# A change to a kernel

A Trainium2 kernel in raw Bass. Each change is traced through the code before it is run; then its result is given, and at the end why.

## The inputs

From the reference program:

~~~python
kernel_name = 'mk_hybrid_d1_jaxref_r8_90fca9'
~~~

The reference program's inputs, by name, type and shape:

~~~text
L0_attn_a_x: float32 [4, 1024, 128]
L0_attn_a_omega_proj_w: float32 [2016, 128]
L0_attn_a_omega_proj_b: float32 [2016]
L0_attn_a_omega_out_w: float32 [128, 64]
L0_attn_a_omega_out_b: float32 [128]
L0_attn_a_vq_proj_in_w: float32 [64, 128]
L0_attn_a_vq_proj_in_b: float32 [64]
L0_attn_a_vq_proj_out_w: float32 [128, 64]
L0_attn_a_vq_proj_out_b: float32 [128]
L0_attn_a_codebook: float32 [32, 64]
L0_attn_a_omega_mix: float32 []
L0_attn_a_vq_mix: float32 []
L0_attn_a_norm_w: float32 [128]
L0_attn_b_Wq: float32 [16, 8, 128]
L0_attn_b_bq: float32 [16, 8]
L0_attn_b_Wk: float32 [16, 8, 128]
L0_attn_b_bk: float32 [16, 8]
L0_attn_b_Wv: float32 [16, 8, 128]
L0_attn_b_bv: float32 [16, 8]
L0_attn_b_Wo: float32 [128, 128]
L0_attn_b_bo: float32 [128]
L0_ffn_router_w: float32 [8, 128]
L0_ffn_w1: float32 [8, 128, 256]
L0_ffn_w2: float32 [8, 256, 128]
~~~

## The kernel

This version passes the check below. Parts that the changes do not touch are left out, as marked.

~~~python
from contextlib import ExitStack
import concourse.bass as bass
from concourse import mybir
ALU = mybir.AluOpType
ACT = mybir.ActivationFunctionType
AX = mybir.AxisListType
F32 = mybir.dt.float32
F32R = mybir.dt.float32r
I32 = mybir.dt.int32
U32 = mybir.dt.uint32
SP, PE = mybir.EngineType.SP, mybir.EngineType.PE
P = 128
B, L, D = 4, 1024, 128
TPB = L // P
BLK = 512
NBLK = B * L // BLK
TPK = BLK // P
LNA = 4
RMS_GROUPS = ((0, 2), (2, 2), (4, 2), (6, 2))
OD = 64
VD, VC = 64, 32
E, HID = 8, 256
CH = HID // P
H, DH = 16, 8
HG = 4
NG = H // HG
# ... lines 27 to 29 left out
LN_EPS, RMS_EPS, NORM_EPS = 1e-5, 1e-6, 1e-12
RSQRT_MAGIC = 1597463007.0
OMEGA_HALF = OD * OD // 2
C_ID, C_NMQ, C_NMK, C_IOTA, C_ONE, C_END = 0, 128, 129, 130, 162, 163
# ... lines 34 to 103 left out
def hybrid_layer(nc, a, out):
    AR, DR = bank_order()
    ctx = ExitStack()
    with ctx:
        def sb(name, shape, dt=F32):
            return ctx.enter_context(nc.sbuf_tensor(name, shape, dt))
# ... lines 110 to 121 left out
        SC = sb("SC", [P, 4096])
        VH = sb("VH", [P, 2048])
        Vg = sb("Vg", [P, 2, TPB, HG, RB])
# ... lines 125 to 131 left out
        woT = sb("woT", [P, D])
# ... lines 133 to 136 left out
        cbb = sb("cbb", [P, D])
        small = sb("small", [P, 64])
        ones = sb("ones", [P, P])
        ones_r = sb("ones_r", [P, P], F32R)
        crow_r = sb("crow_r", [P, B * D], F32R)
        hb = sb("hb", [P, TPK, D])
        hbs = sb("hbs", [P, B, TPB, D])
        tri = sb("tri", [P, P])
        ident = cst[:, C_ID:C_ID + P]
# ... lines 146 to 158 left out
        hbA = w2f.rearrange("p (r t d) -> p r t d", r=LNA, d=D)
        par_buf = (VH[:], w2f)
# ... lines 161 to 176 left out
        xs = [nc.dram_tensor(f"xs{b}", (RT * P, D), F32, kind="Internal").ap() for b in range(B)]
        yd = [nc.dram_tensor(f"yd{b}", (RT * P, D), F32, kind="Internal").ap() for b in range(B)]
        wqf = Vg[:].rearrange("p a t j r -> p (a t j r)")[:, 0:2 * NG * P]
        st = sb("st", [P, LNA * TPK, 6])
        mv = sb("mv", [P, LNA * TPK, 2])
# ... lines 182 to 187 stand in the diff
        hsum = sb("hsum", [P, NBLK])
        hm = sb("hm", [P, B])
        lgT = sb("lgT", [E, BLK])
        lgb = sb("lgb", [P, TPB, E])
# ... lines 192 to 218 left out
        Ub = vgf[0:OD, 1024:1280].rearrange("p (b j) -> p b j", b=B)
        Nn = SC[0:OD, 1024:1280].rearrange("p (b j) -> p b j", b=B)
        Wout = vgf[0:OD, 1280:1408]
        Wouth = vgf[0:OD, 1408:1536]
# ... lines 223 to 225 left out
        code = vgf[0:VC, 1728:1792]
        coden = vgf[0:VC, 1792:1856]
# ... lines 228 to 231 left out
        row = lgT[0:1, :].rearrange("p (k d) -> p k d", k=4)
        cbrow = vgf[0:1, 1920:2048]
# ... lines 234 to 240 left out
        ssn = sb("ssn", [VC, 2])
# ... lines 242 to 250 left out
        bvc = sb("bvc", [P, 1])
        mix = small[:, 0:1]
        vqm = small[:, 1:2]
        six = ps("six", [P, 6, BLK])
        big, s1 = six[:, 0:4], six[:, 4:6]
        sm = six[:, 2:6].rearrange("p (r a) n -> p r (a n)", a=2)
        acc = ps("acc", [P, BLK])
        misc = ps("misc", [P, BLK])
# ... lines 259 to 266 stand in the diff
            "vq_ready", "crow_done", "crow_ready", "mg_ready", "cb_ready", "cbr_done", "cbr_taken", "cbb_done",
            "cbb_ready", "a2_done", "a2_sq", "t_ready", "x1_ready",
            "empty_ready", "emptied0", "emptied1", "emptied2", "emptied3", "tri_ready", "tri_step", "rows_ready", "rows_turned", "rows_stored",
            "lgs_done", "d2_ready", "ed2_ready", "both_ready", "rank_done", "dest_ready", "tw_ready",
# ... lines 271 to 274 left out
            "act_filled", "act_taken", "max_filled", "max_taken", "pv_done", "acc_stored",
            "qkp_done", "qkp_taken", "qk_split", "high_masked", "mx_ready", "pool_step", "mx_merged", "q_shifted", "qs_ready",
            "ot_done", "o_normed", "obt_done", "obt_stored", "wo_done", "x_added", "x_biased",
            "vg_ready", "out_stored", "mx_zeroed")}
# ... lines 279 to 284 stand in the diff
            return sum(LN_BLOCKS[1:kind]) + n + 1
        def sparse_index(f, b):
            return B * f + b
        def beside_index(f, b):
# ... lines 289 to 297 left out
        def ln_beside(kind, n):
            return sum(("ln", k, m) not in AR for k in range(kind + 1) for m in range(LN_BLOCKS[k])
                       if (k, m) <= (kind, n))
        def h_turned(kind, n):
            if ("ln", kind, n) in AR:
                return G_("act_filled"), AR["ln", kind, n] + 1
            return G_("lnt_done"), ln_beside(kind, n)
        def h_copied(kind, n):
            if ("ln", kind, n) in AR:
                return G_("act_taken"), AR["ln", kind, n] + 1
            return G_("ht_ready"), ln_beside(kind, n)
# ... lines 309 to 314 left out
        def bank_a1(n):
            return misc[:] if n % 2 == 0 else acc[:]
        def bank_a2(n):
            return six[:, n, :] if n < 6 else acc[:] if n == 6 else six[:, 3, :]
        line_bank, unit_bank = s1[:, 0, :], big[:, 2, :]
        def result_bank(n):
            return big[:, 3, :] if n % 2 else acc[:]
        def rows_bank(f, b):
            return six[:, 3, :] if f and b < 3 else misc[:]
        def route_bank(f, b):
            return six[:, 0, :] if f == 0 and b == 0 else s1[:, 1, :]
# ... lines 326 to 340 left out
        def _(sp):
            xv = a["x"].rearrange("b (p i) d -> p b (i d)", p=P)
            for b in range(B):
                sp.dma_start(x[:, b * L:(b + 1) * L], xv[:, b, :]).then_inc(x_loaded[b], 16)
                if b == 0:
                    sp.dma_start(cst[:], a["cst"]).then_inc(G_("cst_loaded"), 16)
            sp.dma_start(w_om, a["w_om"]).then_inc(G_("wom_loaded"), 16)
            for dst, src in ((Wout, a["woutT"]), (wpi, a["wpiT"]), (wpo, a["wpoT"]), (code, a["cb"]),
                             (row[0:1, 0, :], a["bpo"]), (row[0:1, 1, :], a["bout"]), (row[0:1, 2, :], a["bo"]),
                             (bpc[:], a["bpi"].rearrange("a n -> n a")), (bpb, a["bpi"].broadcast_to([B, VD])),
                             (mix, a["mix"].broadcast_to([P, 1])), (vqm, a["vqm"].broadcast_to([P, 1])),
                             (nwb[:], a["nw"].broadcast_to([P, D])), (bvc[:], a["bv"].rearrange("a n -> n a"))):
                sp.dma_start(dst, src).then_inc(G_("vq_loaded"), 16)
            for dst, src in ((wqf[:, 0:NG * P], a["wqs"]), (wqf[:, NG * P:2 * NG * P], a["wks"]),
                             (rwf[:], a["rwT"])):
                sp.dma_start(dst, src).then_inc(G_("wqk_loaded"), 16)
# ... lines 357 to 367 stand in the diff
                             ).then_inc(G_(f"emptied{b}"), 16)
            sp.wait_ge(G_("empty_ready"), 1)
            empty_lines(0)
            for hv in range(2):
                sp.wait_ge(G_("par_taken"), 4 * (hv + 1))
                for b in range(B):
                    sp.dma_start(Ub[hv * 32:(hv + 1) * 32, b, :],
                                 par_buf[hv][b:b + 1, :].rearrange("o (i j) -> o i j", j=OD)
                                 ).then_inc(G_("ub_loaded"), 16)
            sp.wait_ge(G_("ub_loaded"), 32 * B)
            sp.dma_start(w1s[:].rearrange("p (e h) -> p e h", e=E),
                         a["w1"].rearrange("e d h -> d e h")).then_inc(G_("w1_loaded"), 16)
            sp.dma_start(w2s[:], a["w2"].rearrange("e (c h) d -> h (e c) d", c=CH)).then_inc(G_("w2_loaded"), 16)
            for b in range(1, B):
                empty_lines(b)
            def load_lines(f, b):
                n = sparse_index(f, b)
                sp.wait_ge(G_(f"sent{b}"), 16 * SEND * (f + 1))
                if n >= 2:
                    sp.wait_ge(G_("lines_turned"), RGROUPS * (n - 1))
                for g in range(RGROUPS):
                    if n:
                        sp.wait_ge(G_(f"line{g}"), 16 * n)
                    if f and b == 0 and g == 0:
                        sp.wait_ge(G_("act_filled"), AR["exp", STEP1 - STEPS - 1, HG - 1] + 1)
                    if f and b == 0 and g == 4:
                        sp.wait_ge(G_("act_filled"), len(AR))
                    t = slice(TG * g, min(RT, TG * (g + 1)))
                    sp.dma_start(lines_in[b][:, t, :], xs[b].rearrange("(r p) d -> p r d", p=P)[:, t, :]
                                 ).then_inc(G_(f"line{g}"), 16)
            def keep_lines(f, b, g):
                n = RGROUPS * sparse_index(f, b) + g
                sp.wait_ge(G_("yg_stored"), n + 1)
                t = slice(TG * g, min(RT, TG * (g + 1)))
                sp.dma_start(yd[b].rearrange("(r p) d -> p r d", p=P)[:, t, :],
# ... lines 403 to 405 left out
            def store(b, u):
                sp.dma_start(ov[:, ds(b, 1), u, :], x[:, ds(b * L + u * BLK, BLK)]
# ... lines 408 to 416 left out
            for b in range(B):
                for u in range(2):
                    sp.wait_ge(G_("mixed"), mixed_count(1, b, u))
                    store(b, u)
            sp.wait_ge(G_("out_stored"), 16 * NBLK)
        @block.gpsimd
        def _(pl):
            pl.memset(ones[:], 1.0).then_inc(G_("fills_done"), 1)
            pl.memset(empty, 0.0).then_inc(G_("empty_ready"), 1)
            pl.wait_ge(G_("fills_done"), 1)
            pl.tensor_copy(ones_r[:], ones[:]).then_inc(G_("fills_done"), 1)
            pl.wait_ge(G_("cst_loaded"), 16)
            pl.wait_ge(G_("wqk_loaded"), 48)
# ... lines 430 to 465 left out
            def residual_add(n):
                pl.wait_ge(G_("t_ready"), n + 1)
                pl.tensor_tensor(x[:, n * BLK:(n + 1) * BLK], x[:, n * BLK:(n + 1) * BLK], tA[:, n % 2, :],
                                 ALU.add).then_inc(G_("x1_ready"), 1)
            def low_part(kind, n):
                pl.wait_ge(*h_copied(kind, n))
                pl.tensor_tensor(hTl[:, ds((n % 4) * BLK, BLK)], hf_block(n), hTh[:, ds((n % 4) * BLK, BLK)]
                                 .bitcast(F32), ALU.subtract).then_inc(G_("hlo_ready"), 1)
            def hf_block(n):
                return VH[:, ds(1024 + (n % 2) * BLK, BLK)]
            def early_rows(f, b):
                pl.wait_ge(G_("scale_ready"), 1)
                for c in range(TPB):
                    ins = pl.tensor_scalar(hbs[:, b, c, :], x[:, b * L + c * D:b * L + (c + 1) * D],
                                           mv[:, c, 0:1], rs[:, c:c + 1], ALU.subtract, ALU.mult)
# ... lines 481 to 483 left out
            for s, (hi, lo) in enumerate(((wqh, wql), (wkh, wkl))):
                pl.tensor_copy(hi[:], wq4[:, s]).then_inc(G_("wqk_split"), 1)
                pl.wait_ge(G_("wqk_split"), 2 * s + 1)
                pl.tensor_tensor(lo[:], wq4[:, s], hi[:].bitcast(F32), ALU.subtract).then_inc(G_("wqk_split"), 1)
# ... lines 488 to 490 left out
            for n in range(6, NBLK):
# ... lines 492 to 498 left out
            fetch_batch(0, 0)
            send(0, 3)
            fetch_start(0, 1)
# ... lines 502 to 508 stand in the diff
            def group_values(g):
                v = Vst.rearrange("p (t h d) -> p t h d", t=TPB, d=DH)[:, :, HG * g:HG * (g + 1), :]
                pl.tensor_tensor(Vg[:, g % 2, :, :, 0:DH], v, one.broadcast_to([P, TPB, HG, DH]), ALU.mult).then_inc(G_("vg_ready"), 1)
            def split_out(G, task):
# ... lines 513 to 518 left out
                pl.tensor_tensor(tr[:, task % 2, :], qf[:, task % 2, :], mask.broadcast_to([P, BLK]), ALU.mult
                                 ).then_inc(G_("high_masked"), 1)
                pl.wait_ge(G_("high_masked"), 4 * G + task + 1)
                pl.tensor_tensor(dst, qf[:, task % 2, :], tr[:, task % 2, :].bitcast(F32), ALU.add
# ... lines 523 to 525 left out
            def mix_results(b, u, k):
                pl.wait_ge(G_(f"back{b}{u}"), 16 * TPB)
                pl.wait_ge(G_("weights_ready"), b - 1)
                half = slice(TPK * u, TPK * (u + 1))
                y = lines_back[b][:, k, half, :]
                xh = x[:, ds(b * L + u * BLK, BLK)].rearrange("p (i d) -> p i d", d=D)
                mixing(pl.tensor_tensor(y, y, pw[:, b, k, half].rearrange("p (i o) -> p i o", o=1)
                                        .broadcast_to([P, TPK, D]), ALU.mult))
                ins = pl.tensor_tensor(xh, xh, y, ALU.add)
# ... lines 535 to 538 left out
            def minus_max(G, half):
# ... lines 540 to 543 left out
                link(pl.tensor_scalar(mh[:, :, :, 24].bitcast(F32R), mxc[:], -1.0, None, ALU.mult))
                link(pl.tensor_tensor(mxr[:], mxc[:], mh[:, :, :, 24], ALU.add))
                pl.tensor_scalar(mh[:, :, :, 25], mxr[:], -1.0, None, ALU.mult).then_inc(G_("mx_ready"), 1)
            def shift_queries(G, half):
                pl.wait_ge(*act_taken("turn", G, half))
                qh = Q[:, G % NG, half * BLK:(half + 1) * BLK]
                pl.tensor_tensor(qh, turned[:], qh.bitcast(F32), ALU.add).then_inc(G_("q_shifted"), 1)
# ... lines 551 to 604 left out
            for G in range(GROUPS):
# ... lines 606 to 640 left out
                if G == 0:
                    for i in range(6, TPB):
                        fetch(0, 3, i)
                    pl.wait_ge(G_("cbb_ready"), 1)
# ... lines 645 to 659 left out
        def _(act):
            def ht_out(kind, n, guard=None):
                act.wait_ge(*h_turned(kind, n))
                if guard is not None:
                    act.wait_ge(*guard)
                ring = ("ln", kind, n) in AR
                bank = act_banks[AR["ln", kind, n] % ACT_BANKS] if ring else misc[:]
# ... lines 667 to 676 stand in the diff
                    act.wait_ge(G_("a2_sq"), n)
                for i in range(TPK):
                    ins = act.activation(sqA[:, i * D:(i + 1) * D], bank_a2(n)[:, i * P:(i + 1) * P], ACT.Square,
                                         accum_out=ssq[:, n * TPK + i:n * TPK + i + 1])
                ins.then_inc(G_("a2_sq"), 1)
            bqs = small[:, 8:8 + NG]
            def proj_out(G, task):
# ... lines 684 to 687 left out
                bias = bqs[:, g:g + 1] if q else bqk[:, NG + g:NG + g + 1]
                if G == 0:
                    act.wait_ge(G_("qkp_done"), task + 1)
                    bank = misc[:]
                else:
                    bank = taken_bank("proj", G, task)
                act.activation(qf[:, q, :], bank, ACT.Identity, bias=bias, scale=DH ** -0.5 if q else 1.0
                               ).then_inc(G_("act_taken" if G else "qkp_taken"), 1)
            def lo_free(kind, n):
                return G_("hlo_ready"), low_count(kind, n) - 2
            def rows_out(f, b, u):
# ... lines 699 to 701 left out
                act.activation(hfs[:, u * BLK:(u + 1) * BLK], rows_bank(f, b), ACT.Copy).then_inc(G_("rows_stored"), 1)
# ... lines 703 to 705 left out
            def lines_out(f, b, g):
# ... lines 707 to 711 left out
                act.activation(hTs[:, n % 2, 0:w], line_bank[:, 0:w], ACT.Copy).then_inc(G_("lines_stored"), 1)
            def result_out(f, b, g):
# ... lines 714 to 718 left out
                act.activation(ys[:, n % 3, 0:w], result_bank(n)[:, 0:w], ACT.Copy).then_inc(G_("yg_stored"), 1)
# ... lines 720 to 743 left out
                        ht_out(2, (s - 33) // 3)
                    elif not f and s in (41, 43, 45, 46):
                        proj_out(0, (41, 43, 45, 46).index(s))
                result_out(f, B - 1, RGROUPS - 1)
# ... lines 748 to 753 stand in the diff
                second_weight(0, 0)
                for u in range(2):
                    rows_out(0, 1, u)
                second_weight(0, 1)
                act.wait_ge(G_("attw_loaded"), 64)
                act.activation(bqs, bqk[:, 0:NG], ACT.Copy, scale=DH ** -0.5).then_inc(G_("qs_ready"), 1)
                act.wait_ge(G_("qs_ready"), 1)
                act.wait_ge(G_("ub_loaded"), 32 * B)
# ... lines 762 to 766 left out
            def attention_end(e):
                if e in (2, 3):
                    act.wait_ge(G_("obt_done"), e - 1)
                    act.activation(oT2[:, (e - 2) * BLK:(e - 1) * BLK], misc[:], ACT.Copy).then_inc(G_("obt_stored"), 1)
# ... lines 771 to 775 left out
            def side_task(s):
# ... lines 777 to 779 left out
                if task[0] == "v":
                    if task[1] >= 2 and task[1] % 2 == 0:
                        act.wait_ge(G_("vg_ready"), 2 * task[1])
                    act.activation(Vst[:, (task[1] % 2) * BLK:(task[1] % 2 + 1) * BLK], taken_bank(*task), ACT.Copy
# ... lines 784 to 786 left out
                elif task[0] == "route":
                    act.activation(hfe[:, task[2] * BLK:(task[2] + 1) * BLK], taken_bank(*task), ACT.Copy
                                   ).then_inc(G_("act_taken"), 1)
                elif task[0] == "turn":
                    if 2 * task[1] + task[2]:
                        act.wait_ge(G_("q_shifted"), 2 * task[1] + task[2])
                    act.activation(turned[:], taken_bank(*task), ACT.Copy).then_inc(G_("act_taken"), 1)
                elif task[0] == "rows":
                    act.activation(oT2[:, task[2] * BLK:(task[2] + 1) * BLK], taken_bank(*task), ACT.Copy
# ... lines 796 to 798 left out
            def acc_out(i):
# ... lines 800 to 802 left out
                act.activation(accS, acc[:], ACT.Copy).then_inc(G_("acc_stored"), 1)
# ... lines 804 to 824 left out
        def _(dve):
            link = Chain(dve, G_("dve_step"))
            def rsqrt_guess(v, y):
                yi = y.bitcast(I32)
                link(dve.tensor_scalar(yi, v.bitcast(I32), 1, None, ALU.arith_shift_right))
                link(dve.tensor_scalar(yi, yi, -1.0, RSQRT_MAGIC, ALU.mult, ALU.add))
            def rsqrt_turn(v, y, t):
                link(dve.tensor_tensor(t, y, y, ALU.mult))
                link(dve.scalar_tensor_tensor(out=t, in0=t, scalar=-0.5, in1=v, op0=ALU.mult, op1=ALU.mult))
                link(dve.scalar_tensor_tensor(out=y, in0=t, scalar=1.5, in1=y, op0=ALU.add, op1=ALU.mult))
            def rsqrt(v, y, t):
# ... lines 836 to 852 stand in the diff
                    ins = dve.tensor_scalar(dst[:, i, :], x[:, ds(n * BLK + i * D, D)], mean[:, c, 0:1],
                                            scale[:, c:c + 1], ALU.subtract, ALU.mult)
                ins.then_inc(G_("h_ready"), 1)
# ... lines 856 to 869 stand in the diff
                return ap.broadcast_to([ap.shape[0], B, D])
# ... lines 871 to 908 stand in the diff
            link(dve.tensor_tensor(v4n[:], v4[:], v4[:], ALU.mult))
            link(dve.reduce_sum(ssn[0:B, 1:2], v4n[:], AX.X))
            rsqrt(ssn[:], rsn[:], ntn[:])
# ... lines 912 to 937 stand in the diff
            link(dve.tensor_tensor(crowf[0:1], s1[0:1, 0, :].rearrange("p (b d) -> p b d", b=B),
                                   over_b(row[0:1, 0:1, :]), ALU.add))
            link(dve.scalar_tensor_tensor(out=crowf[0:1], in0=crowf[0:1], scalar=vqm[0:1, :],
# ... lines 941 to 946 stand in the diff
            link(dve.tensor_copy(crowr[0:1].rearrange("p (b d) -> p b d", b=B), crowf[0:1]))
            dve.tensor_tensor(crowr[32:33].rearrange("p (b d) -> p b d", b=B), crowf[0:1],
                              crowr[0:1].bitcast(F32).rearrange("p (b d) -> p b d", b=B), ALU.subtract
                              ).then_inc(G_("crow_ready"), 1)
            for s in range(3):
                dve.wait_ge(G_("om_done"), s + 1)
                z = acc[0:OD, :].rearrange("p (b d) -> p b d", b=B)
                y = Mg[0:OD]
                if s == 0:
                    dve.scalar_tensor_tensor(out=y, in0=z, scalar=1.0 / 6.0, in1=over_b(Wouth.rearrange(
                        "p (o d) -> p o d", o=1)), op0=ALU.mult, op1=ALU.add).then_inc(G_("om_taken"), 1)
                elif s == 1:
                    dve.tensor_tensor(y, z, over_b(Wout.rearrange("p (o d) -> p o d", o=1)), ALU.add
                                      ).then_inc(G_("om_taken"), 1)
                else:
                    link(dve.tensor_tensor(y, z, over_b(Wout.rearrange("p (o d) -> p o d", o=1)), ALU.add))
            dve.scalar_tensor_tensor(out=Mg[0:OD], in0=Mg[0:OD], scalar=mix[0:OD, :], in1=over_b(idb[0:OD]),
                                     op0=ALU.mult, op1=ALU.add).then_inc(G_("mg_ready"), 1)
            def rms_norm(n, blocks):
                tiles = blocks * TPK
                dve.wait_ge(G_("a2_sq"), n + blocks)
                link(dve.tensor_scalar(ve[:, 0:tiles], ssq[:, n * TPK:n * TPK + tiles], 1.0 / D, RMS_EPS,
                                       ALU.mult, ALU.add))
                ln_rsqrt(tiles)
                for k in range(blocks):
                    if n + k >= 2:
                        dve.wait_ge(G_("x1_ready"), n + k - 1)
                    for i in range(TPK):
                        c = k * TPK + i
                        ins = dve.scalar_tensor_tensor(out=tA[:, k % 2, i * D:(i + 1) * D],
                                                       in0=bank_a2(n + k)[:, i * D:(i + 1) * D],
                                                       scalar=rs[:, c:c + 1], in1=nwb[:], op0=ALU.mult, op1=ALU.mult)
                    ins.then_inc(G_("t_ready"), 1)
            def rows_stats(b, u):
                for i in range(TPK):
                    c = TPK * u + i
                    ins = dve.bn_stats(st[:, c, :], x[:, b * L + c * D:b * L + (c + 1) * D])
                return ins
            def rows_spread(mean=mv[:, 0:TPB]):
                link(dve.memset(pad[:], 0.0))
                for c in range(TPB):
                    ins = dve.bn_aggr(mean[:, c, :], st[:, c, :])
                link(ins)
                link(dve.tensor_scalar(ve[:, 0:TPB], mean[:, :, 1], LN_EPS, None, ALU.add))
            def rows_scale():
                rows_spread()
                ln_rsqrt(TPB)
# ... lines 994 to 1010 left out
            def largest_two():
# ... lines 1012 to 1014 left out
                dve.tensor_tensor(d2[:], m8b[:, :, 1], m8b[:, :, 0], ALU.subtract).then_inc(G_("d2_ready"), 1)
# ... lines 1016 to 1160 left out
            def norm_pieces(b, i):
                if i == 0:
                    dve.wait_ge(G_("mixed"), mixed_count(0, b, 1))
                tiles = slice(TPB * b, TPB * (b + 1))
# ... lines 1165 to 1178 left out
            def attention_end(e):
                if e == 0:
                    dve.wait_ge(G_("ot_done"), 1)
                    normalise(8 * B - 1, misc[:]).then_inc(G_("o_normed"), 1)
                elif e in (3, 4):
                    dve.wait_ge(G_("wo_done"), e - 2)
                    add_output(B - 1, e - 3, misc[:]).then_inc(G_("x_added"), 1)
# ... lines 1186 to 1188 left out
            def maxima(s, i):
                t, th = divmod((s + AHEAD) % STEPS, 2)
                dst = mxp[:, th, t, 0:HG:HG - 1] if i else mxp[:, th, t, 1:HG - 1]
                dve.reduce_max(dst, taken_slot("max", s, i).rearrange("p (a n) -> p a n", a=2),
                               AX.X).then_inc(G_("max_taken"), 1)
# ... lines 1194 to 1229 left out
            def early_step(b, g, kk):
                if g == 1 and kk in (1, 4, 8, 9, 11, 15):
# ... lines 1232 to 1234 left out
                    scale_piece(b, k, mv[:, 0:TPB], rs[:, 0:TPB])
# ... lines 1236 to 1246 left out
                elif g == 3 and kk == 9:
                    dve.wait_ge(*max_taken("rank", b))
                    link(dve.tensor_scalar(tilesi[:], rankS[:, TPB * E:], float(P - 1), None, ALU.add))
                    link(dve.tensor_scalar(tilesi[:], tilesi[:], 7, None, ALU.arith_shift_right))
                    dve.tensor_copy(tilesf[:], tilesi[:]).then_inc(G_("tiles_ready"), 1)
            for s in range(STEP0, STEP1):
# ... lines 1253 to 1262 left out
                if 0 <= G < GROUPS - NG and g < 2 and kk == 6:
                    ln_norm(2, 2 * b + 2 + g)
                if (G, kk) in late_stats:
                    late, k = late_stats[G, kk]
                    dve.wait_ge(G_("pool_mixed"), 2 * late - 2)
                    tiles = slice(TPB * late, TPB * (late + 1))
                    scale_piece(late, k, mv2[:, tiles], rs2[:, tiles])
# ... lines 1270 to 1273 left out
            experts(1)
            for b in range(2, B):
                for u in range(2):
                    add_results(1, b, u)
# ... lines 1278 to 1284 stand in the diff
            pe.wait_ge(G_("cst_loaded"), 16)
# ... lines 1286 to 1303 stand in the diff
            pe.wait_ge(G_("wom_loaded"), 16)
            def omega_params(c):
                if c >= 4:
                    pe.wait_ge(G_("par_taken"), c - 3)
                pe.matmul(big[0:B, c % 4, :], hm[:], w_om[:, c * BLK:(c + 1) * BLK], start=True, stop=True
                          ).then_inc(G_("par_done"), 1)
            for c in range(4):
                omega_params(c)
            pe.wait_ge(G_("cn_ready"), 1)
            pe.transpose(s1[0:VD, 1, 0:VC], coden, ident[0:VC, 0:VC])
            pe.transpose(s1[0:VD, 1, VC:VC + B], v4n[:], ident[0:B, 0:B]).then_inc(G_("cnt_done"), 1)
            omega_params(4)
            omega_params(5)
            pe.wait_ge(G_("cnt_taken"), 1)
            pe.matmul(s1[0:B, 1, 64:64 + VC], vnT[:], cnT[:], start=True, stop=True).then_inc(G_("vsc_done"), 1)
            omega_params(6)
            omega_params(7)
            pe.wait_ge(G_("oh_ready"), 1)
            pe.transpose(s1[0:VC, 1, 128:128 + B], oh[:], ident[0:B, 0:B]).then_inc(G_("oht_done"), 1)
            pe.wait_ge(G_("oht_taken"), 1)
            pe.matmul(s1[0:VD, 1, 160:160 + B], code, ohT[:], start=True, stop=True).then_inc(G_("code_done"), 1)
            pe.wait_ge(G_("vq_ready"), 1)
            for b in range(B):
                ins = pe.matmul(s1[0:1, 0, b * D:(b + 1) * D], vqT[:, b:b + 1], wpo, start=True, stop=True)
            ins.then_inc(G_("crow_done"), 1)
            pe.wait_ge(G_("ub_loaded"), 32 * B)
            pe.wait_ge(G_("ht_ready"), NBLK)
            for b in range(B):
                ins = pe.transpose(misc[0:OD, b * OD:(b + 1) * OD], Ub[:, b, :], ident[0:OD, 0:OD])
            ins.then_inc(G_("ubt_done"), 1)
            def second_offset(n):
                pe.matmul(bank_a2(n).rearrange("p (t d) -> p t d", d=D), ones_r[:],
                          crowr[:, ds(n // 2 * D, D)].rearrange("p (o d) -> p o d", o=1).broadcast_to([P, TPK, D]),
                          start=True, stop=False, skip_group_check=True)
            pe.wait_ge(G_("fills_done"), 2)
            pe.wait_ge(G_("nn_ready"), 1)
            for s in range(3):
                if s:
                    pe.wait_ge(G_("om_taken"), s)
                for b in range(B):
                    ins = pe.matmul(acc[0:OD, b * D:(b + 1) * D], Nn[:, b, :], Wout if s == 0 else Mg[0:OD, b, :],
# ... lines 1345 to 1440 left out
            def lines_result(f, b, q):
# ... lines 1442 to 1448 left out
                for r in range(2 * q, min(RT, 2 * q + 2)):
                    for c in range(CH):
                        at = (r % 2 * CH + c) * P
# ... lines 1452 to 1455 left out
            def experts(f):
# ... lines 1457 to 1459 left out
                for s in range(PAIRS * B):
# ... lines 1461 to 1479 left out
                    if not f and s in (33, 36):
                        if s == 36:
                            pe.wait_ge(*h_copied(2, 0))
                        ln_transpose(2, (s - 33) // 3, misc[:]).then_inc(G_("lnt_done"), 1)
                    elif not f and s in (41, 43, 45, 46):
# ... lines 1485 to 1488 left out
                        if task % 2 == 0:
                            pe.wait_ge(G_("hlo_ready"), low_count(2, task // 2))
                        if task:
                            pe.wait_ge(G_("qkp_taken"), task)
                        project(0, task, misc[:]).then_inc(G_("qkp_done"), 1)
                units_turned(f, B - 1, PAIRS - 1)
                for q in (PAIRS - 2, PAIRS - 1):
                    lines_result(f, B - 1, q)
# ... lines 1497 to 1502 stand in the diff
                batch_router(0, 0)
                second_rows(NBLK - 1)
                batch_rank(0, 0)
# ... lines 1506 to 1522 left out
            def attention_end(e):
                if e == 0:
                    pe.wait_ge(G_("acc_stored"), 8 * B)
                    turn_output(misc[:]).then_inc(G_("ot_done"), 1)
                elif e == 1:
                    pe.wait_ge(G_("o_normed"), 1)
                    output_transpose(0, misc[:]).then_inc(G_("obt_done"), 1)
                elif e == 2:
                    pe.wait_ge(G_("obt_stored"), 1)
                    output_transpose(1, misc[:]).then_inc(G_("obt_done"), 1)
                elif e == 3:
                    pe.wait_ge(G_("obt_stored"), 2)
                    output_times_wo(0, misc[:]).then_inc(G_("wo_done"), 1)
                elif e == 4:
                    pe.wait_ge(G_("x_added"), 1)
                    output_times_wo(1, misc[:]).then_inc(G_("wo_done"), 1)
# ... lines 1539 to 1612 left out
            def fill_for_act(s):
# ... lines 1614 to 1621 left out
                elif task[0] == "proj":
                    if task[2] in (0, 2) and task[1] % NG == 0:
                        pe.wait_ge(G_("hlo_ready"), low_count(2, 2 * (task[1] // NG) + task[2] // 2))
# ... lines 1625 to 1740 left out
~~~

## The check

Each version is built for the chip and then run in the instruction-level simulator with its race detector on. The run must end, and the outputs must be finite and agree with the reference within bounds. A version can fail by a data race, a semaphore race, a deadlock, NaN or inf, wrong values, a read of memory that it has not written, or a refusal by the build. The simulator fills memory that was never written with NaN and refuses most reads of bytes that still belong to an earlier tile.

## Change 1, to the kernel above

~~~diff
--- before.py
+++ after.py
@@ -182,6 +182,9 @@
         ve = sb("ve", [P, LNA * TPK])
         rs = sb("rs", [P, LNA * TPK])
         mv2 = sb("mv2", [P, NBLK * TPK, 2])
+        nms = sb("nms", [P, NBLK * TPK])
+        om_bias = sb("om_bias", [OD, OD])
+        om_skew = sb("om_skew", [OD, OD])
         rs2 = sb("rs2", [P, NBLK * TPK])
         nt = sb("nt", [P, LNA * TPK])
         ssq = sb("ssq", [P, NBLK * TPK])
@@ -259,8 +262,8 @@
         act_banks = (six[:, 0, :], six[:, 1, :], misc[:])
         S = {n: sem(n) for n in (
             "x0_loaded", "x1_loaded", "x2_loaded", "x3_loaded", "cst_loaded", "w1_loaded", "w2_loaded",
-            "wom_loaded", "vq_loaded", "attw_loaded", "wqk_loaded", "ub_loaded", "bu0_loaded", "bu1_loaded",
-            "dve_step", "h_ready", "lnt_done", "ht_ready", "hlo_ready",
+            "wom_loaded", "vq_loaded", "attw_loaded", "wqk_loaded", "ub_loaded",
+            "dve_step", "h_ready", "shift_ready", "h_scaled", "bias_loaded", "bias_turned",  "lnt_done", "ht_ready", "hlo_ready",
             "wqk_split", "pool_zeroed", "fills_done",
             "hm_ready", "vqp_done", "par_done", "par_taken", "ubt_done", "nn_ready", "om_done", "om_taken",
             "cn_ready", "cnt_done", "cnt_taken", "vsc_done", "oh_ready", "oht_done", "oht_taken", "code_done",
@@ -279,6 +282,8 @@
         G_ = S.__getitem__
         x_loaded = [G_(f"x{b}_loaded") for b in range(B)]
         block = ctx.enter_context(nc.Block())
+        def norm_count(n):
+            return NBLK // 2 + n + 1
         def ln_count(kind, n):
             return sum(LN_BLOCKS[:kind]) + n + 1
         def low_count(kind, n):
@@ -357,11 +362,7 @@
             for dst, src in ((wvT[:], a["wvT"]), (woT[:], a["woT"]), (bqk[:, 0:NG], a["bqs"]),
                              (bqk[:, NG:2 * NG], a["bks"])):
                 sp.dma_start(dst, src).then_inc(G_("attw_loaded"), 16)
-            for hv in range(2):
-                if hv:
-                    sp.wait_ge(G_("lnt_done"), NBLK)
-                sp.dma_start(par_buf[hv][32:32 + B, :], a["b_om"][:, hv * OMEGA_HALF:(hv + 1) * OMEGA_HALF]
-                             .broadcast_to([B, OMEGA_HALF])).then_inc(G_(f"bu{hv}_loaded"), 16)
+            sp.dma_start(om_bias[:], a["b_om"].rearrange("o (i j) -> (o i) j", j=OD)).then_inc(G_("bias_loaded"), 16)
             def empty_lines(b):
                 sp.dma_start(xs[b].rearrange("(r p) d -> p r d", p=P),
                              empty.rearrange("p (o d) -> p o d", o=1).broadcast_to([P, RT, D])
@@ -502,7 +503,7 @@
             for i in range(TPK):
                 fetch(0, 1, i)
             def bias_block(n):
-                pl.wait_ge(G_("h_ready"), ln_count(2, n))
+                pl.wait_ge(G_("h_ready"), norm_count(n))
                 xb = x[:, ds(n * BLK, BLK)].rearrange("p (t c) -> p t c", c=D)
                 pl.tensor_tensor(xb, xb, cbb[:].rearrange("p (o c) -> p o c", o=1).broadcast_to([P, TPK, D]),
                                  ALU.add).then_inc(G_("x_biased"), 1)
@@ -667,10 +668,30 @@
                 act.activation(VH[:, ds(1024 + (n % 2) * BLK, BLK)], bank, ACT.Copy)
                 act.activation(hTh[:, ds((n % 4) * BLK, BLK)], bank, ACT.Copy
                                ).then_inc(G_("act_taken" if ring else "ht_ready"), 1)
-            for n in range(NBLK):
+            def first_norm(n):
+                act.wait_ge(G_("shift_ready"), n // LNA + 1)
+                if n >= LNA:
+                    act.wait_ge(G_("lnt_done"), n - LNA + 1)
+                scale = rs if n >= LNA else rs2
+                for i in range(TPK):
+                    c = n * TPK + i
+                    at = n % LNA * TPK + i
+                    ins = act.activation(hbA[:, n % LNA, i, :], x[:, c * D:(c + 1) * D], ACT.Identity,
+                                         bias=nms[:, c:c + 1], scale=scale[:, at:at + 1])
+                ins.then_inc(G_("h_scaled"), 1)
+            def first_turned(n):
                 act.wait_ge(G_("lnt_done"), ln_count(0, n))
                 act.activation(hTa[:, n * BLK:(n + 1) * BLK], bank_a1(n), ACT.Copy,
                                accum_out=hsum[:, n:n + 1]).then_inc(G_("ht_ready"), 1)
+            for n in range(0, NBLK, LNA):
+                first_norm(n + 1)
+                first_norm(n + 3)
+                for k in range(LNA):
+                    first_turned(n + k)
+            for c in range(8):
+                act.wait_ge(G_("par_done"), c + 1)
+                act.activation(par_buf[c // 4][0:B, (c % 4) * BLK:(c % 4 + 1) * BLK], big[0:B, c % 4, :], ACT.Copy
+                               ).then_inc(G_("par_taken"), 1)
             def square_sums(n):
                 act.wait_ge(G_("a2_done"), n + 1)
                 if n:
@@ -748,6 +769,10 @@
             def experts_begin():
                 for n in range(NBLK - 1):
                     square_sums(n)
+                act.wait_ge(G_("cbr_done"), 1)
+                act.activation(cbrow, misc[0:1, 256:256 + D], ACT.Copy).then_inc(G_("cbr_taken"), 1)
+                act.wait_ge(G_("cbb_done"), 1)
+                act.activation(cbb[:], misc[:, 0:D], ACT.Copy).then_inc(G_("cbb_ready"), 1)
                 for u in range(2):
                     rows_out(0, 0, u)
                 square_sums(NBLK - 1)
@@ -836,17 +861,17 @@
                 rsqrt_guess(v, y)
                 for _ in range(3):
                     rsqrt_turn(v, y, t)
-            def ln_stats(n, tiles=TPK):
+            def ln_stats(n, tiles, mean):
                 for i in range(tiles):
                     ins = dve.bn_stats(st[:, i, :], x[:, ds(n * BLK + i * D, D)])
                 link(ins)
                 dve.memset(pad[:], 0.0)
                 for i in range(tiles):
-                    ins = dve.bn_aggr(mv[:, i, :], st[:, i, :])
+                    ins = dve.bn_aggr(mean[:, i, :], st[:, i, :])
                 link(ins)
-                link(dve.tensor_scalar(ve[:, 0:tiles], mv[:, 0:tiles, 1], LN_EPS, None, ALU.add))
-            def ln_rsqrt(tiles=TPK):
-                rsqrt(ve[:, 0:tiles], rs[:, 0:tiles], nt[:, 0:tiles])
+                link(dve.tensor_scalar(ve[:, 0:tiles], mean[:, 0:tiles, 1], LN_EPS, None, ALU.add))
+            def ln_rsqrt(tiles=TPK, scale=rs):
+                rsqrt(ve[:, 0:tiles], scale[:, 0:tiles], nt[:, 0:tiles])
             def ln_apply(n, dst, k, mean=mv, scale=rs):
                 for i in range(TPK):
                     c = k * TPK + i
@@ -856,14 +881,7 @@
             def ln_norm(kind, n):
                 if n:
                     dve.wait_ge(*h_turned(kind, n - 1))
-                if kind == 2:
-                    ln_apply(n, hb, n, mv2, rs2)
-                else:
-                    ln_apply(n, hb, 0)
-            def layer_norm(kind, n):
-                ln_stats(n)
-                ln_rsqrt()
-                ln_norm(kind, n)
+                ln_apply(n, hb, n, mv2, rs2)
             def n_is(n, v):
                 return isinstance(n, int) and n == v
             def over_b(ap):
@@ -871,38 +889,33 @@
             for n in range(0, NBLK, LNA):
                 for b in range(n // 2, (n + LNA) // 2):
                     dve.wait_ge(x_loaded[b], 16)
-                ln_stats(n, LNA * TPK)
-                ln_rsqrt(LNA * TPK)
-                if n == LNA:
-                    dve.wait_ge(G_("vq_loaded"), 13 * 16)
-                    link(dve.tensor_tensor(coden, code, code, ALU.mult))
-                    link(dve.memset(ssn[:], 1.0))
-                    link(dve.reduce_sum(ssn[:, 0:1], coden, AX.X))
-                    link(dve.tensor_scalar(row[0:1, 3, :], row[0:1, 1, :], mix[0:1, :], None, ALU.mult))
-                    link(dve.tensor_scalar(Wouth, Wout, 0.5, None, ALU.mult))
-                    dve.wait_ge(G_("cbr_done"), 1)
-                    dve.tensor_tensor(cbrow, s1[0:1, 1, 256:256 + D], row[0:1, 2, :], ALU.add
-                                      ).then_inc(G_("cbr_taken"), 1)
-                for k in range(LNA):
+                mean, scale = (mv, rs) if n else (mv2, rs2)
+                ln_stats(n, LNA * TPK, mean)
+                ln_rsqrt(LNA * TPK, scale)
+                tiles = slice(n * TPK, (n + LNA) * TPK)
+                dve.scalar_tensor_tensor(out=nms[:, tiles], in0=mean[:, 0:LNA * TPK, 0], scalar=-1.0,
+                                         in1=scale[:, 0:LNA * TPK], op0=ALU.mult, op1=ALU.mult
+                                         ).then_inc(G_("shift_ready"), 1)
+                for k in range(0, LNA, 2):
                     if n:
                         dve.wait_ge(G_("lnt_done"), n + k - LNA + 1)
-                    ln_apply(n + k, hbA[:, k], k)
+                    ln_apply(n + k, hbA[:, k], k, mean, scale)
+            dve.wait_ge(G_("vq_loaded"), 13 * 16)
+            link(dve.tensor_tensor(coden, code, code, ALU.mult))
+            link(dve.memset(ssn[:], 1.0))
+            link(dve.reduce_sum(ssn[:, 0:1], coden, AX.X))
+            link(dve.tensor_scalar(row[0:1, 3, :], row[0:1, 1, :], mix[0:1, :], None, ALU.mult))
+            link(dve.tensor_scalar(Wouth, Wout, 0.5, None, ALU.mult))
+            dve.wait_ge(G_("bias_turned"), 1)
+            link(dve.tensor_tensor(om_skew[:], s1[0:OD, 1, 0:OD], om_bias[:], ALU.subtract))
             dve.memset(both[:, TPB * E:(TPB + 1) * E], 0.0)
             dve.tensor_tensor(upto[:], iota[:, 0:E].rearrange("p (e o) -> p e o", o=1).broadcast_to([P, E, E]),
                               iota[:, 0:E].rearrange("p (o e) -> p o e", o=1).broadcast_to([P, E, E]), ALU.is_ge)
-            dve.wait_ge(G_("cbb_done"), 1)
-            dve.tensor_copy(cbb[:], s1[:, 0, 0:D]).then_inc(G_("cbb_ready"), 1)
             dve.wait_ge(G_("ht_ready"), NBLK)
             dve.wait_ge(G_("cst_loaded"), 16)
             hs2 = hsum[:].rearrange("p (b u) -> p b u", u=2)
             link(dve.tensor_tensor(hm[:], hs2[:, :, 0], hs2[:, :, 1], ALU.add))
             dve.tensor_scalar(hm[:], hm[:], 1.0 / L, None, ALU.mult).then_inc(G_("hm_ready"), 1)
-            def omega_params(c):
-                dve.wait_ge(G_(f"bu{c // 4}_loaded"), 16)
-                dve.wait_ge(G_("par_done"), c + 1)
-                buf, cols = par_buf[c // 4], slice((c % 4) * BLK, (c % 4 + 1) * BLK)
-                dve.tensor_tensor(buf[0:B, cols], big[0:B, c % 4, :], buf[32:32 + B, cols], ALU.add
-                                  ).then_inc(G_("par_taken"), 1)
             dve.wait_ge(G_("vqp_done"), 1)
             link(dve.tensor_tensor(v4[:], s1[0:B, 0, 64:128], bpb, ALU.add))
             link(dve.tensor_scalar(vT[:], s1[0:VD, 0, 0:B], bpc[:, 0:1], None, ALU.add))
@@ -912,26 +925,21 @@
             link(dve.tensor_scalar(rsn[:], rsn[:], 1.0 / NORM_EPS, None, ALU.min))
             dve.tensor_scalar(coden, code, rsn[:, 0:1], None, ALU.mult)
             dve.tensor_scalar(v4n[:], v4[:], rsn[0:B, 1:2], None, ALU.mult).then_inc(G_("cn_ready"), 1)
-            for c in range(4):
-                omega_params(c)
             dve.wait_ge(G_("cnt_done"), 1)
             dve.tensor_copy(cnT[:], s1[0:VD, 1, 0:VC])
             dve.tensor_copy(vnT[:], s1[0:VD, 1, VC:VC + B]).then_inc(G_("cnt_taken"), 1)
-            omega_params(4)
-            omega_params(5)
             dve.wait_ge(G_("vsc_done"), 1)
             link(dve.tensor_copy(sc4[:], s1[0:B, 1, 64:64 + VC]))
             link(dve.max(m84[:], sc4[:]))
             link(dve.max_index(ix4[:], m84[:], sc4[:]))
             link(dve.tensor_copy(if4[:], ix4[:, 0:1]))
             dve.tensor_scalar(oh[:], iota[0:B, :], if4[:, 0:1], None, ALU.is_equal).then_inc(G_("oh_ready"), 1)
-            omega_params(6)
-            omega_params(7)
             dve.wait_ge(G_("oht_done"), 1)
             dve.tensor_copy(ohT[:], s1[0:VC, 1, 128:128 + B]).then_inc(G_("oht_taken"), 1)
             dve.wait_ge(G_("code_done"), 1)
             link(dve.tensor_tensor(vqT[:], s1[0:VD, 1, 160:160 + B], vT[:], ALU.subtract))
             dve.tensor_tensor(vqT[:], vqT[:], vT[:], ALU.add).then_inc(G_("vq_ready"), 1)
+            dve.wait_ge(G_("par_done"), 8)
             link(dve.memset(crowf, 0.0))
             link(dve.tensor_copy(crowr.rearrange("p (b d) -> p b d", b=B), crowf))
             dve.wait_ge(G_("crow_done"), 1)
@@ -941,6 +949,9 @@
                                           in1=over_b(row[0:1, 3:4, :]), op0=ALU.mult, op1=ALU.add))
             idb = ident.rearrange("p (o d) -> p o d", o=1)
             dve.tensor_copy(Mg[OD:P], over_b(idb[OD:P]))
+            dve.wait_ge(G_("ub_loaded"), 32 * B)
+            link(dve.tensor_tensor(Ub, Ub, om_skew[:].rearrange("p (o j) -> p o j", o=1).broadcast_to([OD, B, OD]),
+                                   ALU.subtract))
             dve.wait_ge(G_("ubt_done"), 1)
             dve.tensor_tensor(Nn[:], misc[0:OD, 0:B * OD].rearrange("p (b j) -> p b j", b=B), Ub,
                               ALU.subtract).then_inc(G_("nn_ready"), 1)
@@ -1278,7 +1289,7 @@
         @block.tensor
         def _(pe):
             def ln_transpose(kind, n, bank):
-                pe.wait_ge(G_("h_ready"), ln_count(kind, n))
+                pe.wait_ge(G_("h_ready"), norm_count(n))
                 for i in range(TPK):
                     ins = pe.transpose(bank[:, i * P:(i + 1) * P], hb[:, i, :], ident)
                 return ins
@@ -1286,18 +1297,16 @@
             for n in range(NBLK):
                 if n >= 2:
                     pe.wait_ge(G_("ht_ready"), n - 1)
-                pe.wait_ge(G_("h_ready"), n + 1)
+                if n % 2:
+                    pe.wait_ge(G_("h_scaled"), n // 2 + 1)
+                else:
+                    pe.wait_ge(G_("h_ready"), n // 2 + 1)
                 for i in range(TPK):
                     ins = pe.transpose(bank_a1(n)[:, i * P:(i + 1) * P], hbA[:, n % LNA, i, :], ident)
                 ins.then_inc(G_("lnt_done"), 1)
                 if n == LNA - 1:
-                    pe.wait_ge(G_("attw_loaded"), 64)
-                    pe.wait_ge(G_("vq_loaded"), 13 * 16)
-                    pe.matmul(s1[0:1, 1, 256:256 + D], bvc[:], woT[:], start=True, stop=True
-                              ).then_inc(G_("cbr_done"), 1)
-                    pe.wait_ge(G_("cbr_taken"), 1)
-                    pe.wait_ge(G_("fills_done"), 1)
-                    pe.matmul(s1[:, 0, 0:D], ones[0:1, :], cbrow, start=True, stop=True).then_inc(G_("cbb_done"), 1)
+                    pe.wait_ge(G_("bias_loaded"), 16)
+                    pe.transpose(s1[0:OD, 1, 0:OD], om_bias[:], ident[0:OD, 0:OD]).then_inc(G_("bias_turned"), 1)
             pe.wait_ge(G_("hm_ready"), 1)
             pe.matmul(s1[0:VD, 0, 0:B], wpi, hm[:], start=True, stop=True)
             pe.matmul(s1[0:B, 0, 64:128], hm[:], wpi, start=True, stop=True).then_inc(G_("vqp_done"), 1)
@@ -1497,6 +1506,14 @@
             def experts_begin():
                 for n in range(NBLK - 1):
                     second_rows(n)
+                pe.wait_ge(G_("attw_loaded"), 64)
+                pe.wait_ge(G_("vq_loaded"), 13 * 16)
+                pe.matmul(misc[0:1, 256:256 + D], bvc[:], woT[:], start=True, stop=False)
+                pe.matmul(misc[0:1, 256:256 + D], ones[0:1, 0:1], row[0:1, 2, :], start=False, stop=True
+                          ).then_inc(G_("cbr_done"), 1)
+                pe.wait_ge(G_("cbr_taken"), 1)
+                pe.matmul(misc[:, 0:D], ones[0:1, :], cbrow, start=True, stop=True).then_inc(G_("cbb_done"), 1)
+                pe.wait_ge(G_("cbb_ready"), 1)
                 for u in range(2):
                     turn_rows(0, 0, u)
                 pe.wait_ge(G_("wqk_loaded"), 48)
~~~

### Trace

1. The hunks in order.
 - New SBUF tensors: `nms` [128,32], `om_bias` and `om_skew` [64,64]. Growth is 128+256+256 = 640 bytes per partition.
 - Semaphores: `bu0_loaded` and `bu1_loaded` go; `shift_ready`, `h_scaled`, `bias_loaded`, `bias_turned` come.
 - `norm_count(n)` = 4+n+1 replaces `ln_count(2, n)` in `bias_block` and `ln_transpose`.
 - SP: the two bias loads into `par_buf[hv][32:36]` become one load of `om_bias`. A wait on `lnt_done` goes.
 - ACT: `first_norm` for odd blocks, copies of the eight omega banks, and the `cbrow` and `cbb` copies in `experts_begin`.
 - DVE: `ln_stats` and `ln_rsqrt` take their targets, `nms` is written, only even blocks are applied, `om_skew` is made, the omega additions go, and `Ub` is corrected in place.
 - PE: waits split by parity, a transpose of `om_bias` into `s1` bank 1, and the cbr/cbb matmuls moved to `misc`.

2. Space and shapes. The SBUF total cannot be formed from the printed lines, and 640 bytes is small. `b_om` viewed as `(o i) j` with j=64 gives [64,64] from 4096 elements, which matches `OMEGA_HALF` = 2048 for each half.

3. Do the counts of the first norm agree? DVE applies k = 0, 2 for n = 0 and n = 4, so `h_ready` reaches 1, 2, 3, 4 for blocks 0, 2, 4, 6. PE waits for `n // 2 + 1` on even n: 1, 2, 3, 4. ACT runs `first_norm` for 1, 3, 5, 7, so `h_scaled` is 1 to 4, and PE waits for 1, 2, 3, 4 on odd n. The first phase now ends at 4, and `norm_count(0)` = 5 is the next increment, provided that LN_BLOCKS[1] is 0. That constant is left out, though only kind 2 is seen in `ln_norm` calls.

4. Can ACT, PE and DVE block each other there? ACT runs norm 1, norm 3, turned 0 to 3, norm 5, norm 7, turned 4 to 7. `first_norm(5)` needs `lnt_done` >= 2 and `first_norm(7)` needs 4, both already met by `first_turned(3)`, which waits for 4. PE at n=4 needs `ht_ready` >= 3, and at n=5 needs 4, both given by turned 0 to 3. DVE at n=4, k=0 needs `lnt_done` >= 1, and at k=2 needs 3. No cycle.

5. Are the scale and bias operands right and ordered? Group 0 puts its means in `mv2[:, 0:16]` and scales in `rs2[:, 0:16]`; group 1 uses `mv` and `rs`. ACT takes `rs2` for n < 4 and `rs` otherwise, at column `n % LNA * TPK + i`. Block 5, i=2 reads `rs[:, 6]` and `nms[:, 22]`; DVE wrote `nms[:, 16:32]` from `rs[:, 0:16]`, so index 6 matches. The result is rs*x - mean*rs. `shift_ready` is incremented by the `nms` instruction, behind linked writes of the scale and behind the `x_loaded` waits. DVE's group 1 does not overwrite `rs2`, so ACT's reads of it in group 0 are safe. Later DVE writes stand behind `wait_ge(G_("ht_ready"), NBLK)`. This holds.

6. Slot reuse in `hbA`: block n on ACT waits `lnt_done` >= n-3, the transpose of block n-4. For n=7 this is 4, the end of block 3. Closed by `act.wait_ge(G_("lnt_done"), n - LNA + 1)`.

7. The omega banks. PE writes `big[0:B, c % 4]`, with `par_taken` >= c-3 for c >= 4; ACT waits `par_done` c+1 and copies. At c=4, PE waits for `par_taken` 1, which is the release of bank 0. `par_buf[1]` is `w2f`, which holds `hbA`; ACT has passed `lnt_done` >= 8 in `first_turned(7)` before writing there. SP reads after `par_taken` 4 and 8. The bias is no longer in these values, so `Ub` arrives as U without b.

8. The transpose of `om_bias`. PE waits `bias_loaded` 16, writes `s1[0:64, 1, 0:64]`, increments `bias_turned`; DVE waits and writes `om_skew` = b^T - b. PE writes that bank again only after `cn_ready`, which DVE raises later. DVE's new work before `hm_ready` needs only `vq_loaded` and `bias_turned`, neither of which depends on `hm_ready`.

9. The correction of `Ub`. DVE has:
 `dve.wait_ge(G_("ub_loaded"), 32 * B)`
 `link(dve.tensor_tensor(Ub, Ub, om_skew..., ALU.subtract))`
 `dve.wait_ge(G_("ubt_done"), 1)`
 PE has:
 `pe.wait_ge(G_("ub_loaded"), 32 * B)`
 `pe.wait_ge(G_("ht_ready"), NBLK)`
 `pe.transpose(misc[0:OD, ...], Ub[:, b, :], ident[0:OD, 0:OD])`, then `ubt_done`.
 Is PE's read ordered before DVE's write? The write precedes DVE's wait for `ubt_done`, so that wait orders nothing for it. DVE's last earlier wait on PE is `crow_done`, incremented by the matmul before the transposes. The eight loads bring `ub_loaded` to 128, which releases both engines at the same value. `ht_ready` comes from ACT and was met long before.

10. Is the opposite order given instead? PE waits for nothing from DVE between `vq_ready` and the transposes, and `vq_ready` is raised before the subtraction. So neither order exists: DVE writes 64 partitions of `Ub` while PE may be reading the same bytes. The algebra wants misc = U^T from the unmodified U, since U^T - (U - (b^T - b)) = (U+b)^T - (U+b). If the write came first, the transpose would carry skew^T = -skew as well and `Nn` would be off. The overview in the Trainium skill says that engines are independent and that unsynchronised access to one memory is a hazard, so the two queues cannot be taken as ordered. In the version before, DVE only read `Ub` here, and two readers of `Ub`, which is in SBUF, do not conflict.

11. Remaining places. In `experts_begin`, PE accumulates bv*woT and bo into `misc[0:1, 256:384]` with start True then False, in one group. It waits `cbr_taken`, writes `misc[:, 0:128]`, and waits `cbb_ready` before `turn_rows(0, 0, u)`. ACT reaches its waits after `square_sums` 0 to 6, which PE's `second_rows` 0 to 6 feed. `ones` is covered by the `fills_done` wait of 2. Pool's wait on `cbb_ready` for `cbb` remains. Whether the bytes of `cbrow` are reused before then lies in left-out lines.

12. Weighing. The first-norm split, omega copies and cbb move hold in the printed lines. The in-place subtraction on `Ub` is unordered with PE's four transposes on every schedule, and it comes before the experts phase. The forecast is a report from the race detector on `Ub`, with wrong values only as the lesser alternative.

Verdict before the run: it fails with a data race (chance of passing: 4 in 100).

### Result

The version failed with a data race.

~~~text
RaceCondition: Single-core race (core 0)
READ(Vg) without proper synchronization with prior op WRITE(Vg) which is DVE instruction #152, but this READ is only synchronized with DVE instructions through #146.
Prior Instruction I-5581 : DVE TensorTensor wait:S[ub_loaded]>=128 out=[dt.float32@Vg_set+1024:[[2048, 64], [1, 256]]] in=[dt.float32@Vg_set+1024:[[2048, 64], [1, 256]], dt.float32@om_skew_set:[[64, 64], [0, 4], [1, 64]]] op=AluOpType.subtract  update:S[dve_step]++1
Current Instruction I-8632 :  PE Matmult wait:S[ht_ready]>=8 out=[dt.float32@misc_set:[[512, 64], [1, 64]]] in=[dt.float32@cst_set:[[163, 64], [1, 64]], dt.float32@Vg_set+1024:[[2048, 64], [1, 64]]] start_tensor_calc=True stop_tensor_calc=True is_transpose=True tile_size=(64, 64) tile_position=(0, 0) 
~~~

## Trying a fix

Steps 9 and 10 found it: I-5581 is the in-place subtraction on `Ub` (bytes of `Vg`), and I-8632 is PE's transpose of it. DVE instruction #152 lies beyond the #146 that PE is synchronized with. The write must follow `ubt_done`, because the transpose needs the unmodified U.

~~~diff
--- before.py
+++ after.py
@@ -951,7 +951,7 @@
             dve.tensor_copy(Mg[OD:P], over_b(idb[OD:P]))
             dve.wait_ge(G_("ub_loaded"), 32 * B)
+            dve.wait_ge(G_("ubt_done"), 1)
             link(dve.tensor_tensor(Ub, Ub, om_skew[:].rearrange("p (o j) -> p o j", o=1).broadcast_to([OD, B, OD]),
                                    ALU.subtract))
-            dve.wait_ge(G_("ubt_done"), 1)
             dve.tensor_tensor(Nn[:], misc[0:OD, 0:B * OD].rearrange("p (b j) -> p b j", b=B), Ub,
                               ALU.subtract).then_inc(G_("nn_ready"), 1)
~~~

`ubt_done` is raised by the last of PE's four transposes, which finish in order, so the write of `Ub` now follows all four reads, and `misc` holds U^T without the bias. `Nn` becomes U^T - U + b^T - b, as wanted. PE needs nothing from the moved subtraction before `ubt_done`, so no cycle arises, and no count changes. The remaining risk is a second fault behind this one, likely around `cbrow`, `row` or left-out uses of `misc`. Chance of passing: 85 in 100.

The patched version passed the check.

The run confirms that the subtraction on `Ub` belongs after `ubt_done`; the patched version was not run on a chip. The patch cures the fault and adds no wait. It gives up only the overlap of that subtraction with PE's transposes and keeps the whole change. No second fault appeared around `cbrow`, `row` or `misc`, and the check asked for no other mending. The rest of the change was tested together with it.

## Why change 1 failed

The rule, from the overview skill page, is that engines are independent and unsynchronised access to one memory is a real hazard. Before the change these lines were safe because DVE only read `Ub` here, and did so after `ubt_done`.

A chip could be harmed: if the subtraction lands first, the transpose gives U^T + skew and `Nn` counts the bias term twice.

The trace in hindsight. The forecast was right. Steps 9 and 10 decided it: the same release at 128, the subtraction ahead of the `ubt_done` wait, and no PE wait on DVE between `vq_ready` and the transposes.

Two details are false. Step 1 says "copies of the eight omega banks"; there are eight chunks in four banks, as `big[0:B, c % 4]` in step 7 shows. Step 10 has a wrong sign: if the write came first, the transpose would carry -skew^T = +skew, not "skew^T = -skew". Its conclusion that `Nn` would be off stands.

Step 3 rested on the unprinted `LN_BLOCKS`, and step 11 left the reuse of `cbrow` open. The patched version keeps those lines unchanged, so its pass settles both doubts for the simulator.

To carry over. When a change turns a buffer that two engines only read into one updated in place, check that the other engine's read is ordered against the write: before it where the reader needs the old bytes, after it where it needs the new ones. Two engines waiting on the same DMA count are not ordered with each other by that wait.
